# A change to a kernel

A Trainium2 kernel in raw Bass. Each change is traced through the code before it is run; then its result is given, and at the end why.

## The inputs

The reference program's inputs, by name, type and shape:

~~~text
L0_attn_x: float32 [2, 1024, 512]
L0_attn_wq: float32 [512, 512]
L0_attn_bq: float32 [512]
L0_attn_wk: float32 [512, 512]
L0_attn_bk: float32 [512]
L0_attn_wv: float32 [512, 512]
L0_attn_bv: float32 [512]
L0_attn_wo: float32 [512, 512]
L0_attn_bo: float32 [512]
L0_ffn_W_router: float32 [512, 8]
L0_ffn_W_gate: float32 [512, 1376]
L0_ffn_W_up: float32 [512, 1376]
L0_ffn_W_down: float32 [1376, 512]
L0_ffn_sA_gate: float32 [512, 8]
L0_ffn_sB_gate: float32 [8, 1376]
L0_ffn_sA_up: float32 [512, 8]
L0_ffn_sB_up: float32 [8, 1376]
L0_ffn_sA_down: float32 [1376, 8]
L0_ffn_sB_down: float32 [8, 512]
L0_ffn_A_gate: float32 [8, 512, 8]
L0_ffn_B_gate: float32 [8, 8, 1376]
L0_ffn_A_up: float32 [8, 512, 8]
L0_ffn_B_up: float32 [8, 8, 1376]
L0_ffn_A_down: float32 [8, 1376, 8]
L0_ffn_B_down: float32 [8, 8, 512]
L0_ffn_expert_bias: float32 [8]
~~~

## The kernel

This version passes the check below. Parts that the changes do not touch are left out, as marked.

~~~python
import math
from contextlib import ExitStack
import concourse.bass as bass
from concourse import mybir
ALU = mybir.AluOpType
ACT = mybir.ActivationFunctionType
F32 = mybir.dt.float32
F32R = mybir.dt.float32r
P = 128
BATCH, SEQ, D = 2, 1024, 512
TOK = BATCH * SEQ
KD = D // P
TILES = TOK // P
TB = SEQ // P
GT = 4
GN = GT * P
GROUPS = TOK // GN
GB = GROUPS // BATCH
HEADS, DK = 16, 32
HC = P // DK
LO = DK // 2
E, R = 8, 8
TOP_K = 2
ER = E * R
DFF = 1376
FC = -(-DFF // P)
NZ = 2 * ER + 2 * R + E
NV = D + NZ
VA = 3 * P
AUG = DK + 1
UPW = 2 * KD * P
UPB = 2 * 2 * P
UPC = UPW + UPB
DNC = D + ER
DNB = DNC // ER
SHG = P // DK
SHN = -(-FC // SHG)
SH = ER
SL = ER + 2 * R
SH2 = 96
EPS_LN, EPS = 1e-5, 1e-8
RSCALE = 1.0 / R
STAGE2_LOADS = 10
SPLIT_FROM = TILES - 2 * KD
WQ_PART = {SPLIT_FROM + k: k for k in range(KD)}
WO_PART = {SPLIT_FROM + KD + k: k for k in range(KD)}
WO_CHUNK, X3_CHUNK, WQ_CHUNK = 2, 5, 8
ROUTE_STEPS = 10
INPUTS = {
    "x": (TOK, D), "wkT": (P, KD, D), "wvT": (P, KD, D), "wqT": (P, KD, D), "woT": (P, KD, D),
    "bk": (1, D), "bv": (P, KD, DK), "bo": (1, D), "bq": (P, KD), "a_all": (P, KD, NZ), "ebias": (1, E),
    "ffn_up": (P, FC, UPC), "ffn_dn": (P, FC, DNC), "b_dn": (P, 2, D), "sa_dn": (P, SHN, P), "sb_dn": (P, D),
    "ident": (P, P), "headmask": (P, HC), "headcol": (P, KD, DK), "lomask": (P, 1), "headrow": (P, P), "earlier": (1, E, E), "zmask": (P, 1),
}
def program(nc, dram, out, scr_x, scr_z, scr_att):
    ctx = ExitStack()
    with ctx:
        def sem(name):
            return ctx.enter_context(nc.semaphore(name))
        def sb(name, shape, dt=F32):
            return ctx.enter_context(nc.sbuf_tensor(name, shape, dt))
        ident = sb("ident_sb", [P, P])
        wtok = sb("wtok", [P, TILES, E])
        bdn = sb("bdn", [P, 2, D], F32R)
        dn_raw = sb("dn_raw", [P, FC, DNC])
        sb_dn = sb("sb_dn_sb", [P, D])
        kvacc = sb("kvacc", [P, BATCH, KD, AUG])
        kvb = sb("kvb", [P, KD, DK])
        bo_b = sb("bo_b", [P, D])
        bq_c = sb("bq_c", [P, KD])
        nbq = sb("nbq", [P, KD])
        lomask = sb("lomask_sb", [P, 1])
        place = [-(-nc.sbuf_base // 32) * 32]
        def at(name, shape, dt=F32):
            size = 4 * math.prod(shape[1:])
            t = nc.alloc_sbuf_tensor_at(name, shape, dt, offset=place[0])
            place[0] += -(-size // 32) * 32
            assert place[0] <= nc.sbuf_usable_end, (name, place[0])
            return t
        up_at = place[0]
        up_raw = at("up_raw", [P, FC, UPC])
        base = place[0]
        place[0] = up_at + 4 * WO_CHUNK * UPC
        wo_h = at("wo_h", [P, KD, D], F32R)
# ... lines 85 to 119 left out
        place[0] = m_l_at
        w_raw = at("w_raw", [P, 2, KD, D])
        raw_end = place[0]
        place[0] = end_at
# ... lines 124 to 202 left out
        bank = [ctx.enter_context(nc.psum_tensor(f"bank{i}", [P, 512], F32)) for i in range(2)]
        pair = ctx.enter_context(nc.psum_tensor("bank23", [P, 2, 512], F32))
        bank += [pair[:, 0, :], pair[:, 1, :]]
        bank += [ctx.enter_context(nc.psum_tensor(f"bank{i}", [P, 512], F32)) for i in range(4, 8)]
# ... lines 207 to 217 left out
        wv_in = [sem(f"wv_in{k}") for k in range(KD)]
        a_in = sem("a_in")
        bn_done = sem("bn_done")
        dene_done = sem("dene_done")
        wseth_done = sem("wseth_done")
        wsetl_done = sem("wsetl_done")
        xin_in = [sem("xin_even"), sem("xin_odd")]
        ln_stats = sem("ln_stats")
        ln_rstd = sem("ln_rstd")
        ln_done = sem("ln_done")
        xt_ready = sem("xt_ready")
        xth_done = sem("xth_done")
        xtl_done = sem("xtl_done")
        k_ready = sem("k_ready")
        kb_done = sem("kb_done")
        kexp_done = sem("kexp_done")
        kf_done = sem("kf_done")
        va_ready = sem("va_ready")
        va_done = sem("va_done")
        vf_done = sem("vf_done")
        vz_ready = sem("vz_ready")
        zraw_done = sem("zraw_done")
        rexp_done = sem("rexp_done")
        zhi_done = sem("zhi_done")
        zst_done = sem("zst_done")
        kv_ready = sem("kv_ready")
        kvacc_done = sem("kvacc_done")
        zt_ready = sem("zt_ready")
        zt_done = sem("zt_done")
        scr_xd = [sem("scr_x_even"), sem("scr_x_odd")]
        scr_zd = sem("scr_zd")
        route_step = sem("route_step")
        rden1_done = sem("rden1_done")
        score_done = sem("score_done")
        ahead_done = sem("ahead_done")
        rank_done = sem("rank_done")
        sel_done = sem("sel_done")
        route_done = sem("route_done")
        krelu_done = sem("krelu_done")
        vare_done = sem("vare_done")
        s2_in = sem("s2_in")
        nbq_done = sem("nbq_done")
        up_in = sem("up_in")
        up_late_in = sem("up_late_in")
        dn_in = sem("dn_in")
        kvm_done = sem("kvm_done")
        kvt_ready = sem("kvt_ready")
        kvt_h_done = sem("kvt_h_done")
        kvt_l_done = sem("kvt_l_done")
        m_ready = sem("m_ready")
        m_h_done = sem("m_h_done")
        m_l_done = sem("m_l_done")
        woh_done = sem("woh_done")
        wol_done = sem("wol_done")
        wqh_done = sem("wqh_done")
        wql_done = sem("wql_done")
        hrow_done = sem("hrow_done")
        bdnh_done = sem("bdnh_done")
        zd_ready = sem("zd_ready")
        sa_in = sem("sa_in")
        sh_ready = sem("sh_ready")
        dnm_done = sem("dnm_done")
        x3a_in = sem("x3a_in")
        x3_in = sem("x3_in")
        q_ready = sem("q_ready")
        qrelu_done = sem("qrelu_done")
        qmax_done = sem("qmax_done")
        qexp_done = sem("qexp_done")
        q_done = sem("q_done")
        kcur_done = sem("kcur_done")
        den_ready = sem("den_ready")
        rden_done = sem("rden_done")
        rrh_done = sem("rrh_done")
        rr_done = sem("rr_done")
        exp_ready = sem("exp_ready")
        qn_done = sem("qn_done")
        qnh_done = sem("qnh_done")
        qnl_done = sem("qnl_done")
        att_ready = sem("att_ready")
        x3r_in = [sem(f"x3r_in{j}") for j in range(GT)]
        xbo_done = sem("xbo_done")
        att_done = sem("att_done")
        att_out = sem("att_out")
# ... lines 301 to 326 left out
        def wait(eng, s, value):
            if not isinstance(value, int) or value > 0:
                eng.wait_ge(s, value)
        def tiles(eng, body):
            body(0, 0, 0)
            body(1, 0, 1)
            with eng.Fori(0, SPLIT_FROM // 2 - 1) as p:
                body(2 * p + 2, p + 1, 0)
                body(2 * p + 3, p + 1, 1)
            for t in range(SPLIT_FROM, TILES):
                body(t, t // 2, t % 2)
        def behind(t, n):
            return not isinstance(t, int) or t >= n
        def ahead(t, n):
            return not isinstance(t, int) or t + n < TILES
        block = ctx.enter_context(nc.Block())
        @block.sync
        def _(sp):
            def load_x(t, s):
                sp.dma_start(xin[:, s, :], dram["x"][bass.ds(t * P, P), :]).then_inc(xin_in[s], 16)
            load_x(0, 0)
            sp.dma_start(ident[:], dram["ident"]).then_inc(ident_in, 16)
            for k in range(1, KD, 2):
                sp.dma_start(w_raw[:, 0, k], dram["wkT"][:, k]).then_inc(wk_in[k], 16)
            load_x(1, 1)
            for k in range(KD):
                sp.dma_start(w_raw[:, 1, k], dram["wvT"][:, k]).then_inc(wv_in[k], 16)
            sp.dma_start(a_raw[:], dram["a_all"]).then_inc(a_in, 16)
            sp.wait_ge(ln_done, 1)
            load_x(2, 0)
            def x3a_load(j):
                for s in range(2):
                    sp.wait_ge(scr_xd[s], 16 * (j + 1))
                sp.dma_start(x3a[:, bass.ds(j, 1)].rearrange("p t i k n -> p t (i k n)").bitcast(F32), scr_x[:, bass.ds(j, 1)]
                             ).then_inc(x3a_in, 16)
            def x3_load(g):
                sp.dma_start(x3[:].rearrange("p t i k n -> p t (i k n)").bitcast(F32), scr_x[:, bass.ds(g * GT, GT)]
                             ).then_inc(x3_in, 16)
            def store_z(t):
                sp.wait_ge(zt_done, t + 1)
                sp.dma_start(scr_z[:, bass.ds(t, 1)], zt[:].rearrange("p (o k) n -> p o (k n)", o=1).bitcast(F32)
                             ).then_inc(scr_zd, 16)
            def stage1(t, s, more=True):
                if more:
                    sp.wait_ge(ln_done, t + 2)
                    load_x(t + 3, 1 - s)
                sp.wait_ge(xtl_done, t + 1)
                sp.dma_start(scr_x[:, bass.ds(t, 1)], xt[:, s:s + 1].rearrange("p o i k n -> p o (i k n)").bitcast(F32)
                             ).then_inc(scr_xd[s], 16)
            stage1(0, 0)
            for dst, name in ((hmask, "headmask"), (hcol, "headcol"), (hrow_raw, "headrow"), (lomask, "lomask"), (bdn_raw, "b_dn"), (sb_dn, "sb_dn")):
                sp.dma_start(dst[:], dram[name]).then_inc(s2_in, 16)
            sp.dma_start(bv_b[:], dram["bv"]).then_inc(s2_in, 16)
            sp.dma_start(bo_b[:], dram["bo"].to_broadcast([P, D])).then_inc(s2_in, 16)
            sp.wait_ge(wsetl_done, 2 * KD)
            sp.dma_start(w_raw[:, 0], dram["woT"]).then_inc(s2_in, 16)
            sp.dma_start(w_raw[:, 1], dram["wqT"]).then_inc(s2_in, 16)
            def load_up(c, done=up_in):
                sp.dma_start(up_raw[:, bass.ds(c, 1)], dram["ffn_up"][:, bass.ds(c, 1)]).then_inc(done, 16)
            def load_dn(c):
                sp.dma_start(dn_raw[:, bass.ds(c, 1)], dram["ffn_dn"][:, bass.ds(c, 1)]).then_inc(dn_in, 16)
            stage1(1, 1)
            with sp.Fori(0, GT) as p:
                stage1(2 * p + 2, 0)
                store_z(2 * p)
                x3a_load(p)
                load_dn(2 * p)
                stage1(2 * p + 3, 1)
                store_z(2 * p + 1)
                load_dn(2 * p + 1)
            for t in range(2 * GT + 2, TILES):
                stage1(t, t % 2, more=(t + 3 < TILES))
                if t < TILES - 1:
                    store_z(t - 2)
                if t < FC:
                    load_dn(t - 2)
                elif t == FC:
                    load_dn(FC - 2)
                    load_dn(FC - 1)
                elif t < FC + 3:
                    load_up(t - FC - 1)
            sp.wait_ge(k_ready, TILES)
            x3_load(1)
            sp.wait_ge(kf_done, TILES)
            sp.dma_start(sa_dn[:], dram["sa_dn"]).then_inc(sa_in, 16)
            for t in range(TILES - 3, TILES - 1):
                store_z(t)
            def x4_load(g):
                sp.dma_start(x4[:, bass.ds(g % 2, 1)].rearrange("p o t i k n -> p (o t) (i k n)").bitcast(F32),
                             scr_x[:, bass.ds(g * GT, GT)]).then_inc(x4_in, 16)
            def z4_load(g):
                sp.dma_start(z4[:].rearrange("p t k n -> p t (k n)").bitcast(F32), scr_z[:, bass.ds(g * GT, GT)]
                             ).then_inc(z4_in, 16)
            def x3r_load(t, s):
                sp.dma_start(x3r[:, s, :], dram["x"][bass.ds(t * P, P), :]).then_inc(x3r_in[s], 16)
            def att_store(g, more):
                for j in range(GT):
                    t = g * GT + j
                    sp.wait_ge(att_done, t + 1)
                    sp.dma_start(scr_att[bass.ds(t * P, P), :], x3r[:, j, :]).then_inc(att_out, 16)
                if more:
                    sp.wait_ge(att_out, 16 * GT * (g + 1))
                    for j in range(GT):
                        x3r_load((g + 1) * GT + j, j)
            sp.wait_ge(q_ready, KD)
            for c in range(X3_CHUNK, WQ_CHUNK):
                load_up(c)
            sp.wait_ge(bdn_done, 1)
            for j in range(2):
                x3r_load(j, j)
            store_z(TILES - 1)
            sp.wait_ge(scr_zd, 16 * (TILES + 1))
# ... lines 439 to 456 left out
            def res_load(g):
                sp.dma_start(res[:], scr_att[bass.ds(g * GN, GN), :].rearrange("(j p) n -> p j n", p=P)).then_inc(res_in, 16)
            def store(g):
                for j in range(GT):
                    sp.wait_ge(o_done, g * GT + j + 1)
                    sp.dma_start(out[bass.ds((g * GT + j) * P, P), :], res[:, j, :]).then_inc(out_done, 16)
            res_load(0)
            with sp.Fori(0, GROUPS - 1) as g:
                sp.wait_ge(u_ready, g * FC + 1)
                sp.wait_ge(x4_in, 16 * (g + 1))
# ... lines 467 to 475 left out
        def _(pool):
# ... lines 477 to 483 left out
            def rstd_of(t):
                pool.wait_ge(ln_stats, t + 1)
                nc.gpsimd.tensor_tensor(vare[:], mv[:, 1:2], epsln[:], ALU.add).then_inc(vare_done, 1)
                pool.wait_ge(vare_done, t + 2)
                nc.gpsimd.tensor_tensor(rstd[:], vare[:], mhalf[:], ALU.pow).then_inc(ln_rstd, 1)
            tt = nc.gpsimd.tensor_tensor
            def links(t):
                done = 0
                def link(ins):
                    nonlocal done
                    done += 1
                    ins.then_inc(route_step, 1)
                    pool.wait_ge(route_step, t * ROUTE_STEPS + done)
                return link
            def route(t, more=True):
# ... lines 499 to 515 left out
                link(tt(ssum[:, 0:1], ssum[:, 0:1], minus[:], ALU.pow))
                tt(wtok[:, bass.ds(t, 1), :].rearrange("p o e -> p (o e)"), sel[:], ssum[:, 0:1].to_broadcast([P, E]),
                   ALU.mult).then_inc(route_done, 1)
            rstd_of(0)
            pool.wait_ge(wk_in[KD - 1], 16)
            pool.dma_start(bk_b[:], dram["bk"].to_broadcast([P, D])).then_inc(bk_in, 16)
            pool.wait_ge(wv_in[1], 16)
            rstd_of(1)
            pool.dma_start(eb_b[:], dram["ebias"].to_broadcast([P, E])).then_inc(consts_in, 16)
            pool.dma_start(earlier[:].rearrange("p a b -> p (a b)"),
                           dram["earlier"].rearrange("o a b -> o (a b)").to_broadcast([P, E * E])).then_inc(consts_in, 16)
            pool.dma_start(bq_c[:], dram["bq"]).then_inc(consts_in, 16)
            pool.dma_start(zmask[:], dram["zmask"]).then_inc(consts_in, 16)
            rstd_of(2)
            with pool.Fori(0, TILES - 3) as t:
                route(t)
            route(TILES - 3, more=False)
            def key_sums(b):
                pool.wait_ge(kvacc_done, (b + 1) * TB // 2 + 1)
                tt(kcur[:, b], hcol[:], kvacc[:, b, :, DK:AUG].to_broadcast([P, KD, DK]), ALU.mult).then_inc(kcur_done, 1)
            pool.wait_ge(s2_in, 16 * STAGE2_LOADS)
            key_sums(0)
            route(TILES - 2, more=False)
            route(TILES - 1, more=False)
            key_sums(1)
            def residual(g):
                for j in range(GT):
                    pool.wait_ge(x3r_in[j], 16 * (g + 1))
                    nc.gpsimd.tensor_tensor(x3r[:, j, :], x3r[:, j, :], bo_b[:], ALU.add).then_inc(xbo_done, 1)
            def normalised_lo(g, cs=range(KD)):
                for c in cs:
                    pool.wait_ge(qnh_done, g * KD + c + 1)
                    tt(qn_l[:, c, :], qf[g % 2][:, c, :], qn_h[:, c, :].bitcast(F32), ALU.subtract).then_inc(qnl_done, 1)
            for g in range(GROUPS - 1):
                normalised_lo(g)
                residual(g)
            normalised_lo(GROUPS - 1, (0, 1))
            residual(GROUPS - 1)
        @block.scalar
        def _(act):
            def round_to(dst, src):
                return nc.scalar.activation(dst, src, ACT.Copy)
            def tokens_hi(t, s, uses):
                act.wait_ge(xt_ready, t + 1)
                wait(act, scr_xd[s], 16 * uses)
                round_to(xt_h[:, s].rearrange("p k n -> p (k n)"), ps_xt[:]).then_inc(xth_done, 1)
            def lora_out(t):
                act.wait_ge(zt_ready, t + 1)
                act.wait_ge(scr_zd, 16 * (t + 1))
                pst = ps_zt[:, 0:2 * P].rearrange("p (a n) -> p a n", a=2)
                round_to(zt4[:, :, 1], pst)
                round_to(zt4[0:ER, :, 0], pst[0:ER]).then_inc(zhi_done, 1)
            def stage1(t, half, s):
                first = isinstance(t, int) and t == 0
                if ahead(t, 1):
                    tokens_hi(t + 1, 1 - s, half + s)
                act.wait_ge(kb_done, t + 1)
                nc.scalar.activation(krelu[:], kb[:], ACT.Relu, scale=-1.0).then_inc(krelu_done, 1)
                act.wait_ge(krelu_done, t + 1)
                wait(act, kf_done, t)
                nc.scalar.activation(kexp[:], krelu[:], ACT.Exp, scale=-1.0).then_inc(kexp_done, 1)
                act.wait_ge(va_ready, t + 1)
                round_to(vf[:, s, 0:KD - 1, :, 0:DK], ps_va.rearrange("p (k h n) -> p k h n", h=HC, n=DK)).then_inc(va_done, 1)
                if isinstance(t, int) and t in WQ_PART:
                    act.wait_ge(s2_in, 16 * STAGE2_LOADS)
                    round_to(wq_h[:, WQ_PART[t]], w_raw[:, 1, WQ_PART[t]]).then_inc(wqh_done, 1)
                if isinstance(t, int) and t in WO_PART:
                    round_to(wo_h[:, WO_PART[t]], w_raw[:, 0, WO_PART[t]]).then_inc(woh_done, 1)
                act.wait_ge(zraw_done, t + 1)
                round_to(vf[:, s, KD - 1, :, 0:DK], ps_vz[:, 0:P].rearrange("p (h n) -> p h n", n=DK)).then_inc(vf_done, 1)
                nc.scalar.activation(rexp[:], zraw[:, s, NZ - E:], ACT.Exp, scale=-1.0).then_inc(rexp_done, 1)
                if behind(t, 2):
                    lora_out(t - 2)
            act.wait_ge(vare_done, 1)
            for k in range(0, KD, 2):
                act.dma_start(w_raw[:, 0, k], dram["wkT"][:, k]).then_inc(wk_in[k], 16)
            act.sem_inc(scr_zd, 16)
            for k in range(KD):
                act.wait_ge(wk_in[k], 16)
                round_to(wk_h[:, k], w_raw[:, 0, k]).then_inc(wseth_done, 1)
                if k == 1:
                    tokens_hi(0, 0, 0)
            for k in range(KD):
                act.wait_ge(wv_in[k], 16)
                round_to(wv_h[:, k], w_raw[:, 1, k]).then_inc(wseth_done, 1)
            act.wait_ge(a_in, 16)
            for k in range(0, KD, 2):
                round_to(a_h[:, k:k + 2], a_raw[:, k:k + 2]).then_inc(wseth_done, 1)
            tiles(act, stage1)
            def kvt_hi(b):
                act.wait_ge(kvt_ready, b + 1)
                wait(act, m_ready, b * KD)
                round_to(kvt_h[:].rearrange("p k n -> p (k n)"), ps_kvt[:]).then_inc(kvt_h_done, 1)
            def m_hi(b, cs):
                for c in cs:
                    act.wait_ge(m_ready, b * KD + c + 1)
                    round_to(m_h[:, b, c], ps_m[b][c][:]).then_inc(m_h_done, 1)
            def queries(g, cs=range(KD)):
                for c in cs:
                    n = g * KD + c
                    act.wait_ge(q_ready, n + 1)
                    wait(act, q_done, n - 1)
                    nc.scalar.activation(qexp[:, c % 2, :], ps_q[c % 2][:], ACT.Relu, scale=-1.0,
                                         bias=nbq[:, c:c + 1]).then_inc(qrelu_done, 1)
                    nc.scalar.activation(qf[g % 2][:, c, :], ps_q[c % 2][:], ACT.Relu, bias=bq_c[:, c:c + 1]
                                         ).then_inc(qmax_done, 1)
                    act.wait_ge(qrelu_done, n + 1)
                    nc.scalar.activation(qexp[:, c % 2, :], qexp[:, c % 2, :], ACT.Exp, scale=-1.0).then_inc(qexp_done, 1)
            def reciprocal_hi(g):
                act.wait_ge(rden_done, g + 1)
                round_to(rr[:], den[:]).then_inc(rrh_done, 1)
            def normalised_hi(g, cs):
                wait(act, att_ready, g * GT)
                for c in cs:
                    act.wait_ge(qn_done, g * KD + c + 1)
                    round_to(qn_h[:, c, :], qf[g % 2][:, c, :]).then_inc(qnh_done, 1)
            def normalised(g, more=True):
                reciprocal_hi(g)
                normalised_hi(g, (0, 1))
                if more:
                    queries(g + 1, (0,))
                normalised_hi(g, (2, 3))
            def split_up(c, s, through):
                act.wait_ge(u_ready, through + 1)
                round_to(up_h[:, s, :], up_raw[:, bass.ds(c, 1), :].rearrange("p o n -> p (o n)")).then_inc(uph_done, 1)
            kvt_hi(0)
            act.wait_ge(kb_done, TILES)
# ... lines 643 to 670 left out
            def split_dn(c, s, through):
                act.wait_ge(d_done, through + 1)
                round_to(dn_h[:, s], dn_raw[:, bass.ds(c, 1), :].rearrange("p o (b n) -> p (o b) n", n=ER)).then_inc(dnh_done, 1)
            def chunk(n, c, s, first=False, last=False, before=None):
                start = isinstance(n, int) and n == 0
# ... lines 676 to 689 left out
            def lora_down_hi(g):
                act.wait_ge(zw_done, g + 1)
                round_to(zd1[:], zw[:]).then_inc(zdh_done, 1)
                round_to(zd2[0:ER, :], zw[0:ER, :]).then_inc(zdh_done, 1)
            def weights_out(g):
                act.wait_ge(wexp_ready, g + 1)
                round_to(wexp[:], ps_t[:]).then_inc(wexp_done, 1)
            def group(g, before=None):
# ... lines 698 to 703 left out
                if before is None:
                    act.wait_ge(up_late_in, 16 * (FC - WQ_CHUNK))
                with act.Fori(0, (FC - 3) // 2) as i:
                    chunk(n + 2 * i + 2, 2 * i + 2, 0)
                    chunk(n + 2 * i + 3, 2 * i + 3, 1)
# ... lines 709 to 714 left out
            group(0)
            with act.Fori(1, GROUPS) as g:
                group(g, before=g - 1)
            lora_down_hi(GROUPS - 1)
        @block.vector
        def _(dve):
            def sub(dst, a, b):
                return nc.vector.tensor_tensor(dst, a, b.bitcast(F32), ALU.subtract)
            def stats_of(t, s, uses):
                dve.wait_ge(xin_in[s], 16 * (uses + 1))
                nc.vector.bn_stats(stats[:], xin[:, s, :]).then_inc(bn_done, 1)
                dve.wait_ge(bn_done, t + 1)
                wait(dve, ln_done, t)
                nc.vector.memset(spare[:], 0.0)
                nc.vector.bn_aggr(mv[:], stats[:]).then_inc(ln_stats, 1)
            def normalise(t, s):
                dve.wait_ge(ln_rstd, t + 1)
                wait(dve, xt_ready, t)
                nc.vector.tensor_scalar(xn[:], xin[:, s, :], mv[:, 0:1], rstd[:], ALU.subtract, ALU.mult
                                        ).then_inc(ln_done, 1)
            def tokens_lo(t, s):
                dve.wait_ge(xth_done, t + 1)
                sub(xt_l[:, s].rearrange("p k n -> p (k n)"), ps_xt[:], xt_h[:, s].rearrange("p k n -> p (k n)")
                    ).then_inc(xtl_done, 1)
            def key_values(t, pair):
                dve.wait_ge(kv_ready, t + 1)
                acc = kvacc[:, bass.ds(pair // (TB // 2), 1)].rearrange("p o k n -> p (o k n)")
                nc.vector.tensor_tensor(acc, acc, ps_kv[:, 0:KD * AUG], ALU.add).then_inc(kvacc_done, 1)
                dve.wait_ge(kvacc_done, pair + 2)
            def compare(t):
                dve.wait_ge(rden1_done, t + 1)
                nc.vector.reciprocal(score[:], rden1[:]).then_inc(score_done, 1)
                dve.wait_ge(score_done, 2 * t + 1)
                nc.vector.tensor_tensor(biased[:], score[:], eb_b[:], ALU.add).then_inc(score_done, 1)
                dve.wait_ge(score_done, 2 * t + 2)
                other = biased[:].unsqueeze(1).to_broadcast([P, E, E])
                own = biased[:].unsqueeze(2).to_broadcast([P, E, E])
                nc.vector.tensor_tensor(gt[:], other, own, ALU.is_gt)
                nc.vector.tensor_tensor(eq[:], other, own, ALU.is_equal).then_inc(ahead_done, 1)
            def select(t):
                dve.wait_ge(rank_done, t + 1)
                nc.vector.scalar_tensor_tensor(sel[:], rank[:], float(TOP_K), score[:], ALU.is_lt, ALU.mult
                                               ).then_inc(sel_done, 1)
            def lora_weighted(t, s):
                dve.wait_ge(route_done, t + 1)
                wait(dve, zt_ready, t)
                shared = zraw[:, s, 2 * ER:2 * ER + 2 * R].rearrange("p (a o r) -> p a o r", a=2, o=1)
                nc.vector.tensor_scalar(zst[:, :, SH:].rearrange("p a (b c) -> p a b c", c=2 * R)[:, :, 0:3, 0:R],
                                        shared.to_broadcast([P, 2, 3, R]), RSCALE, None, ALU.mult)
                weight = wtok[:, bass.ds(t, 1), :].unsqueeze(3).to_broadcast([P, 1, E, R])
                for a in range(2):
                    last = nc.vector.tensor_tensor(
                        zst[:, a:a + 1, 0:ER].rearrange("p a (e r) -> p a e r", e=E),
                        zraw[:, s, a * ER:(a + 1) * ER].rearrange("p (a e r) -> p a e r", a=1, e=E), weight, ALU.mult)
                last.then_inc(zst_done, 1)
            def lora_lo(t):
                dve.wait_ge(zhi_done, t + 1)
                pst = ps_zt[:, 0:2 * P].rearrange("p (a n) -> p a n", a=2)
                sub(zt4[ER:, :, 0], pst[0:ER], zt4[0:ER, :, 0])
                nc.vector.scalar_tensor_tensor(zt4[ER:, :, 1], zt4[ER:, :, 1].bitcast(F32), zmask[ER:], pst[ER:], ALU.mult, ALU.add
                                               ).then_inc(zt_done, 1)
            def stage1(t, half, s):
                first = isinstance(t, int) and t == 0
                dve.wait_ge(k_ready, t + 1)
                wait(dve, kf_done, t)
                nc.vector.tensor_tensor(kb[:], ps_k[:], bk_b[:], ALU.add).then_inc(kb_done, 1)
                if not first:
                    compare(t - 1)
                if ahead(t, 1):
                    tokens_lo(t + 1, 1 - s)
                if behind(t, 2):
                    lora_weighted(t - 2, s)
                if ahead(t, 2):
                    stats_of(t + 2, s, half + 1)
                if not first:
                    select(t - 1)
                dve.wait_ge(kexp_done, t + 1)
                if s == 0:
                    wait(dve, kv_ready, t)
                nc.vector.scalar_tensor_tensor(kf[:, s, :], kb[:], 0.0, kexp[:], ALU.max, ALU.add).then_inc(kf_done, 1)
                if isinstance(t, int) and t == TILES - 2:
                    heads_of(0)
                if ahead(t, 2):
                    normalise(t + 2, s)
                dve.wait_ge(vz_ready, t + 1)
                if behind(t, 2):
                    dve.wait_ge(zst_done, t - 1)
                nc.vector.tensor_copy(zraw[:, s], ps_z).then_inc(zraw_done, 1)
                if first:
                    dve.wait_ge(consts_in, 64)
                    nc.vector.tensor_scalar(nbq[:], bq_c[:], -1.0, None, ALU.mult).then_inc(nbq_done, 1)
                if s == 0 and not first:
                    key_values(t - 1, half - 1)
                if isinstance(t, int) and t in WQ_PART:
                    k = WQ_PART[t]
                    dve.wait_ge(wqh_done, k + 1)
                    sub(wq_l[:, k], w_raw[:, 1, k], wq_h[:, k]).then_inc(wql_done, 1)
                if isinstance(t, int) and t in WO_PART:
                    k = WO_PART[t]
                    dve.wait_ge(woh_done, k + 1)
                    sub(wo_l[:, k], w_raw[:, 0, k], wo_h[:, k]).then_inc(wol_done, 1)
                if behind(t, 2):
                    lora_lo(t - 2)
            stats_of(0, 0, 0)
            normalise(0, 0)
            for k in range(KD):
                dve.wait_ge(wseth_done, k + 1)
                sub(wk_l[:, k], w_raw[:, 0, k], wk_h[:, k]).then_inc(wsetl_done, 1)
                if k == 1:
                    tokens_lo(0, 0)
            for k in range(KD):
                dve.wait_ge(wseth_done, KD + k + 1)
                sub(wv_l[:, k], w_raw[:, 1, k], wv_h[:, k]).then_inc(wsetl_done, 1)
                if k == 0:
                    stats_of(1, 1, 0)
# ... lines 830 to 836 left out
            def heads_of(b):
                for c in range(KD):
                    nc.vector.scalar_tensor_tensor(kvb[:, c, :], bv_b[:, c, :], kvacc[:, b, c, DK:AUG],
                                                   kvacc[:, b, c, 0:DK], ALU.mult, ALU.add).then_inc(kvb_done, 1)
                dve.wait_ge(kvb_done, (b + 1) * KD)
                nc.vector.tensor_tensor(kvm[:, b].rearrange("p k (h n) -> p k h n", n=DK),
                                        kvb[:].unsqueeze(2).to_broadcast([P, KD, HC, DK]),
                                        hmask[:].unsqueeze(1).unsqueeze(3).to_broadcast([P, KD, HC, DK]), ALU.mult).then_inc(kvm_done, 1)
            tiles(dve, stage1)
            def kvt_lo(b):
                dve.wait_ge(kvt_h_done, b + 1)
                sub(kvt_l[:].rearrange("p k n -> p (k n)"), ps_kvt[:], kvt_h[:].rearrange("p k n -> p (k n)")
                    ).then_inc(kvt_l_done, 1)
            def m_lo(b, cs):
                for c in cs:
                    dve.wait_ge(m_h_done, b * KD + c + 1)
                    sub(m_l[:, b, c], ps_m[b][c][:], m_h[:, b, c]).then_inc(m_l_done, 1)
            def queries(g, cs=range(KD)):
                for c in cs:
                    n = g * KD + c
                    dve.wait_ge(qmax_done, n + 1)
                    dve.wait_ge(qexp_done, n + 1)
                    nc.vector.tensor_tensor(qf[g % 2][:, c, :], qf[g % 2][:, c, :], qexp[:, c % 2, :], ALU.add).then_inc(q_done, 1)
            def attention(g, js, banks=ps_att):
                for j in js:
                    t = g * GT + j
                    dve.wait_ge(att_ready, t + 1)
                    dve.wait_ge(xbo_done, t + 1)
                    nc.vector.tensor_tensor(x3r[:, j, :], x3r[:, j, :], banks[j % 2][:], ALU.add
                                            ).then_inc(att_done, 1)
            def up_rows(c):
                return up_raw[:, bass.ds(c, 1), :].rearrange("p o n -> p (o n)")
            def split_up_w(c, s, nth):
                dve.wait_ge(uph_done, nth)
                return sub(up_l[:, s, :], up_rows(c)[:, 0:UPW], up_h[:, s, 0:UPW])
            def split_up_b(c, s):
                for r0, r1 in ((0, ER), (SH2, P)):
                    rows = up_h[r0:r1, s, UPW:].rearrange("p (a b n) -> p a b n", a=2, b=2)[:, :, 1]
                    last = sub(rows, up_rows(c)[r0:r1, UPW:].rearrange("p (a b n) -> p a b n", a=2, b=2)[:, :, 1], rows)
                return last
            def split_up(c, s, nth):
                split_up_w(c, s, nth)
                split_up_b(c, s).then_inc(upl_done, 1)
            def shared_down(g, n=SHG):
                for i in range(n):
                    c = (g - 1) * SHG + i
                    dve.wait_ge(sh_ready, c + 1)
                    w = dn_raw[:, bass.ds(c, 1), 0:D].rearrange("p o n -> p (o n)")
                    nc.vector.scalar_tensor_tensor(w, ps_sh[i][:], RSCALE, w, ALU.mult, ALU.add).then_inc(dnm_done, 1)
            def reciprocals(g):
                dve.wait_ge(den_ready, g + 1)
                nc.vector.tensor_scalar(den[:], ps_den[:], EPS, None, ALU.add).then_inc(dene_done, 1)
                dve.wait_ge(dene_done, g + 1)
                nc.vector.reciprocal(den[:], den[:]).then_inc(rden_done, 1)
            def reciprocal_lo(g):
                dve.wait_ge(rden_done, g + 1)
                dve.wait_ge(rrh_done, g + 1)
                nc.vector.scalar_tensor_tensor(rr[:], rr[:].bitcast(F32), lomask[:], den[:], ALU.mult, ALU.add
                                               ).then_inc(rr_done, 1)
            def scaled(g, cs):
                for c in cs:
                    dve.wait_ge(exp_ready, g * KD + c + 1)
                    nc.vector.tensor_tensor(qf[g % 2][:, c, :], qf[g % 2][:, c, :], ps_exp[c][:], ALU.mult).then_inc(qn_done, 1)
            def normalised_lo(g, cs):
                for c in cs:
                    dve.wait_ge(qn_done, g * KD + c + 1)
                    dve.wait_ge(qnh_done, g * KD + c + 1)
                    sub(qn_l[:, c, :], qf[g % 2][:, c, :], qn_h[:, c, :]).then_inc(qnl_done, 1)
# ... lines 905 to 954 left out
            def split_dn(c, s, nth):
                dve.wait_ge(dnh_done, nth)
                sub(dn_l[:, s], dn_raw[:, bass.ds(c, 1), :].rearrange("p o (b n) -> p (o b) n", n=ER), dn_h[:, s]
                    ).then_inc(dnl_done, 1)
            def chunk(n, c, s, last=False, due=None):
# ... lines 960 to 972 left out
            def weights_of(g):
                for a in range(2):
                    last = nc.vector.tensor_copy(wcur[:, :, a * ER:(a + 1) * ER].rearrange("p j (e r) -> p j e r", e=E),
                                                 wtok[:, bass.ds(g * GT, GT), :].unsqueeze(3).to_broadcast([P, GT, E, R]))
                last.then_inc(wcur_done, 1)
            def lora_down_weighted(g):
                dve.wait_ge(zd_ready, g + 1)
                dve.wait_ge(wexp_done, g + 1)
                nc.vector.tensor_tensor(zw[:], ps_zd[:], wexp[:], ALU.mult).then_inc(zw_done, 1)
            def lora_down_lo(g):
                dve.wait_ge(zdh_done, 2 * g + 1)
                sub(zd2[ER:2 * ER, :], zw[0:ER, :], zd1[0:ER, :]).then_inc(zdl_done, 1)
            def results(g):
                dve.wait_ge(res_in, 16 * (g + 1))
                for j in range(GT):
                    dve.wait_ge(o_ready, g * GT + j + 1)
                    nc.vector.tensor_tensor(res[:, j, :], res[:, j, :], ps_out[j][:], ALU.add).then_inc(o_done, 1)
            def late_group(g, before=None):
# ... lines 991 to 999 left out
                chunk(n + 1, 1, 1, due=None if before is None else lambda: results(before))
                with dve.Fori(0, (FC - 3) // 2) as i:
                    chunk(n + 2 * i + 2, 2 * i + 2, 0)
                    chunk(n + 2 * i + 3, 2 * i + 3, 1)
# ... lines 1004 to 1010 left out
            late_group(0)
            with dve.Fori(1, GROUPS) as g:
                late_group(g, before=g - 1)
            lora_down_weighted(GROUPS - 1)
# ... lines 1015 to 1017 left out
        def _(pe):
            def product(dst, lhs, rhs, start, stop, **kw):
                (lh, ll), (rh, rl) = lhs, rhs
                nc.tensor.matmul(dst, lh, rh, start=start, stop=False, **kw)
                nc.tensor.matmul(dst, lh, rl, start=False, stop=False, **kw)
                return nc.tensor.matmul(dst, ll, rh, start=False, stop=stop, **kw)
            def tile_of(dst, s, wh, wl, split_before=None, upper=None):
                for k in range(KD):
                    if split_before is not None:
                        pe.wait_ge(wsetl_done, split_before + k + 1)
                    if upper is not None and k == 2:
                        pe.wait_ge(wsetl_done, upper)
                    last = product(dst, (xt_h[:, s, k, :], xt_l[:, s, k, :]), (wh[:, k, :], wl[:, k, :]),
                                   k == 0, k == KD - 1)
                return last
            def transpose_tokens(t):
                pe.wait_ge(ln_done, t + 1)
                wait(pe, xtl_done, t)
                for k in range(KD):
                    last = nc.tensor.transpose(ps_xt[:, k * P:(k + 1) * P], xn[:, k * P:(k + 1) * P], ident[:])
                last.then_inc(xt_ready, 1)
            def keys_by_values(t, pair, s):
                pe.wait_ge(kf_done, t + 1)
                pe.wait_ge(vf_done, t + 1)
                if s == 0:
                    pe.wait_ge(kvacc_done, pair + 1)
                for c in range(KD):
                    for h in range(HC):
                        col = c * P + h * DK
                        last = nc.tensor.matmul(ps_kv[h * DK:(h + 1) * DK, c * AUG:(c + 1) * AUG],
                                                kf[:, s, col:col + DK], vf[:, s, c, h, :],
                                                start=(s == 0 and c == 0), stop=(s == 1), skip_group_check=True)
                last.then_inc(kv_ready, 1)
            def lora_transposed(t):
                pe.wait_ge(zst_done, t + 1)
                wait(pe, zt_done, t)
                for k in range(2):
                    last = nc.tensor.transpose(ps_zt[:, k * P:(k + 1) * P], zst[:, k, :], ident[:])
                last.then_inc(zt_ready, 1)
            def stage1(t, half, s):
                first = isinstance(t, int) and t == 0
                pe.wait_ge(xtl_done, t + 1)
                wait(pe, kb_done, t)
                tile_of(ps_k[:], s, wk_h, wk_l, split_before=0 if first else None).then_inc(k_ready, 1)
                if ahead(t, 1) and not first:
                    transpose_tokens(t + 1)
                if s == 0 and behind(t, 2):
                    keys_by_values(t - 2, half - 1, 0)
                    keys_by_values(t - 1, half - 1, 1)
                wait(pe, va_done, t)
                tile_of(ps_va, s, va_h[:, :, 0:VA], va_l[:, :, 0:VA], split_before=KD if first else None
                        ).then_inc(va_ready, 1)
                if first:
                    transpose_tokens(1)
                wait(pe, vf_done, t)
                if first:
                    pe.wait_ge(wsetl_done, 2 * KD + 1)
                tile_of(ps_vz, s, va_h[:, :, VA:], va_l[:, :, VA:], upper=2 * KD + 2 if first else None
                        ).then_inc(vz_ready, 1)
                if behind(t, 2):
                    lora_transposed(t - 2)
            pe.sem_inc(u_ready, 1)
            pe.sem_inc(d_done, 1)
            def keep_busy(dst, n):
                for _ in range(n):
                    nc.tensor.matmul(dst[:, 0:P], ident[:], ident[:], start=True, stop=True)
# ... lines 1084 to 1086 left out
            keep_busy(ps_t, 4)
            tiles(pe, stage1)
            def kv_transposed(b):
                pe.wait_ge(kvm_done, b + 1)
                wait(pe, kvt_l_done, b)
                for c in range(KD):
                    last = nc.tensor.transpose(ps_kvt[:, c * P:(c + 1) * P], kvm[:, b, c, :], ident[:])
                last.then_inc(kvt_ready, 1)
            def m_of(b):
                pe.wait_ge(kvt_l_done, b + 1)
                pe.wait_ge(wol_done, KD)
                for c in range(KD):
                    product(ps_m[b][c][:], (kvt_h[:, c, :], kvt_l[:, c, :]), (wo_h[:, c, :], wo_l[:, c, :]),
                            True, True).then_inc(m_ready, 1)
# ... lines 1101 to 1116 left out
            def denominators(g):
                pe.wait_ge(kcur_done, g // GB + 1)
                wait(pe, qn_done, (g - 1) * KD + 1)
                pe.wait_ge(q_done, (g + 1) * KD)
                wait(pe, dnm_done, min(g * SHG, FC))
                wait(pe, rden_done, g)
                for c in range(KD):
                    last = nc.tensor.matmul(ps_den[c * DK:(c + 1) * DK, :], kcur[:, g // GB, c, :], qf[g % 2][:, c, :], start=True, stop=True)
                last.then_inc(den_ready, 1)
            def expand(g):
                pe.wait_ge(rr_done, g + 1)
                wait(pe, qn_done, g * KD)
                for c in range(KD):
                    strip = slice(c * DK, (c + 1) * DK)
                    nc.tensor.matmul(ps_exp[c][:], hrow[strip, :], rr[strip, :], start=True, stop=True).then_inc(exp_ready, 1)
            def attention(g, js, banks=ps_att):
                pe.wait_ge(qnl_done, (g + 1) * KD)
                for j in js:
                    t = g * GT + j
                    if j >= 2:
                        pe.wait_ge(att_done, t - 1)
                    for c in range(KD):
                        rhs = [m[:, bass.ds(g // GB, 1), c, :].rearrange("p o n -> p (o n)") for m in (m_h, m_l)]
                        cols = slice(j * P, (j + 1) * P)
                        last = product(banks[j % 2][:], (qn_h[:, c, cols], qn_l[:, c, cols]), rhs, c == 0, c == KD - 1)
                    last.then_inc(att_ready, 1)
            def shared_down(g):
                cs = range((g - 1) * SHG, min(g * SHG, FC))
                pe.wait_ge(s2_in, 16 * STAGE2_LOADS)
                pe.wait_ge(sa_in, 16)
                pe.wait_ge(dn_in, 16 * FC)
                pe.wait_ge(qn_done, g * KD)
                for c in cs:
                    strip = slice(c % SHG * DK, (c % SHG + 1) * DK)
                    nc.tensor.matmul(ps_sh[c % SHG][:], sa_dn[strip, c // SHG, :], sb_dn[strip, :],
                                     start=True, stop=True).then_inc(sh_ready, 1)
            def group3(g, more=True):
                queries(g, (1, 2, 3))
                shared_down(g)
                attention(g - 1, (0, 1))
                denominators(g)
                attention(g - 1, (2, 3))
                expand(g)
                if more:
                    queries(g + 1, (0,))
# ... lines 1162 to 1194 left out
            def gate_or_up(g, n, s, a, first=False):
# ... lines 1196 to 1202 left out
                for k in range(KD):
                    cols = slice((a * KD + k) * P, (a * KD + k + 1) * P)
                    rhs = [x4[:, bass.ds(g % 2, 1), :, i, k, :].rearrange("p o t n -> p (o t) n") for i in range(2)]
                    product(dst[:], (up_h[:, s, cols], up_l[:, s, cols]), rhs, k == 0, False)
                if first:
# ... lines 1208 to 1214 left out
            def gate_up(g, n, s):
                gate_or_up(g, n, s, 0)
                gate_or_up(g, n, s, 1)
            def down(g, n, s, first=False, last=False, final=False):
                def lora_down(first, last):
                    nc.tensor.matmul(ps_zd[:], dn[:, s, DNB - 1].rearrange("p a n -> p (a n)"), hid_h[:, s, :], start=first,
                                     stop=False, skip_group_check=True)
                    return nc.tensor.matmul(ps_zd[0:ER, :], dn_h[:, s, DNB - 1], hid_l[:, s, :], start=False, stop=last,
                                            skip_group_check=True)
# ... lines 1224 to 1229 left out
                for j in range(GT):
                    if final and j == GT - 1:
                        lora_add(g, range(GT - 1))
                    cols = slice(j * P, (j + 1) * P)
                    for i, (h, w) in enumerate(((hid_h, dn_h), (hid_h, dn_l), (hid_l, dn_h))):
                        d = nc.tensor.matmul(ps_out[j][:], h[:, s, cols], w[:, s, 0:DNB - 1], start=(first and i == 0), stop=False,
                                         skip_group_check=True)
# ... lines 1237 to 1239 left out
            def weights_transposed(g):
                pe.wait_ge(wcur_done, g + 1)
                for j in range(GT):
                    last = nc.tensor.transpose(ps_t[:, j * P:(j + 1) * P], wcur[:, j, :], ident[:])
                last.then_inc(wexp_ready, 1)
            def lora_add(g, js=range(GT)):
                pe.wait_ge(zdl_done, g + 1)
                pe.wait_ge(zdh_done, 2 * g + 2)
                for j in js:
                    cols = slice(j * P, (j + 1) * P)
                    nc.tensor.matmul(ps_out[j][:], zd1[:, cols], bdn[:, 0, :], start=False, stop=False,
                                     skip_group_check=True)
                    nc.tensor.matmul(ps_out[j][:], zd2[:, cols], bdn[:, 1, :], start=False, stop=True,
                                     skip_group_check=True).then_inc(o_ready, 1)
            def group(g, before=None, final=False):
# ... lines 1255 to 1268 left out
                down(g, n, 0, first=True)
                with pe.Fori(0, (FC - 3) // 2) as i:
                    gate_up(g, n + 2 * i + 2, 0)
                    down(g, n + 2 * i + 1, 1)
# ... lines 1273 to 1278 left out
            group(0)
            with pe.Fori(1, GROUPS - 1) as g:
                group(g, before=g - 1)
            group(GROUPS - 1, before=GROUPS - 2, final=True)
            lora_add(GROUPS - 1, (GT - 1,))
def kernel(**inputs):
    import numpy as np
    import concourse.bacc as bacc
    from concourse.bass_utils import run_bass_kernel_spmd
    f32 = np.float32
    given = {k.split("_", 2)[2]: np.asarray(v) for k, v in inputs.items() if k.startswith("L0_ffn_")}
    attn = {k.split("_", 2)[2]: np.asarray(v) for k, v in inputs.items() if k.startswith("L0_attn_")}
    def chunked(w):
        return np.ascontiguousarray(w.reshape(-1, P, w.shape[1]).transpose(1, 0, 2))
    def padded(w, rows, cols):
        full = np.zeros((rows, cols), f32)
        full[:w.shape[0], :w.shape[1]] = w
        return full
    def experts_in(a):
        return a.transpose(1, 0, 2).reshape(a.shape[1], ER)
    def experts_out(b):
        return b.reshape(ER, b.shape[2])
    def blocks(b, shared):
        full = np.zeros((P, 2, b.shape[1]), f32)
        full[0:ER, 0] = full[ER:2 * ER, 0] = full[0:ER, 1] = b
        full[SH:SH + R, 1] = full[SL:SL + R, 1] = full[SH2:SH2 + R, 1] = shared
        return full
    wide = FC * P
    ffn_up = np.zeros((P, FC, UPC), f32)
    for a, side in enumerate(("gate", "up")):
        w = chunked(padded(given[f"W_{side}"], D, wide)).reshape(P, KD, FC, P).transpose(0, 2, 1, 3)
        ffn_up[:, :, a * KD * P:(a + 1) * KD * P] = w.reshape(P, FC, KD * P)
# ... lines 1311 to 1333 left out
    arrays = {
        "x": attn["x"].reshape(TOK, D),
        "wkT": chunked(attn["wk"].T), "wvT": chunked(attn["wv"].T),
        "wqT": chunked(attn["wq"].T), "woT": chunked(attn["wo"].T),
        "bk": attn["bk"].reshape(1, D), "bv": np.repeat(attn["bv"].reshape(KD, HC, 1, DK), DK, axis=2).reshape(KD, P, DK).transpose(1, 0, 2), "bo": attn["bo"].reshape(1, D),
        "bq": attn["bq"].reshape(KD, P).T,
        "a_all": chunked(a_all), "ebias": given["expert_bias"].reshape(1, E),
        "ffn_up": ffn_up, "ffn_dn": chunked(padded(ffn_dn, wide, DNC)),
        "b_dn": np.tile(experts_out(given["B_down"])[None], (2, 1, 1)).reshape(P, 1, D).repeat(2, axis=1),
# ... lines 1343 to 1347 left out
    nc = bacc.Bacc("TRN2", target_bir_lowering=False, num_devices=1)
    dram, feeds = {}, {}
    for name, shape in INPUTS.items():
        feeds[f"in_{name}"] = np.ascontiguousarray(arrays[name])
        assert feeds[f"in_{name}"].shape == shape
        dram[name] = nc.dram_tensor(f"in_{name}", shape, F32, kind="ExternalInput").ap()
    out = nc.dram_tensor("out_0", (TOK, D), F32, kind="ExternalOutput").ap()
    scr_x = nc.dram_tensor("scr_x", (P, TILES, 2 * KD * P), F32, kind="Internal").ap()
    scr_z = nc.dram_tensor("scr_z", (P, TILES, 4 * P), F32, kind="Internal").ap()
    scr_att = nc.dram_tensor("scr_att", (TOK, D), F32, kind="Internal").ap()
    program(nc, dram, out, scr_x, scr_z, scr_att)
    r = run_bass_kernel_spmd(nc, [feeds], core_ids=[0])
    return r.results[0]["out_0"].reshape(BATCH, SEQ, D)
~~~

## The check

Each version is built for the chip and then run in the instruction-level simulator with its race detector on. The run must end, and the outputs must be finite and agree with the reference within bounds. A version can fail by a data race, a semaphore race, a deadlock, NaN or inf, wrong values, a read of memory that it has not written, or a refusal by the build. The simulator fills memory that was never written with NaN and refuses most reads of bytes that still belong to an earlier tile.

## Change 1, to the kernel above

~~~diff
--- before.py
+++ after.py
@@ -40,7 +40,7 @@
 SH2 = 96
 EPS_LN, EPS = 1e-5, 1e-8
 RSCALE = 1.0 / R
-STAGE2_LOADS = 10
+STAGE2_LOADS = 8
 SPLIT_FROM = TILES - 2 * KD
 WQ_PART = {SPLIT_FROM + k: k for k in range(KD)}
 WO_PART = {SPLIT_FROM + KD + k: k for k in range(KD)}
@@ -256,6 +256,8 @@
         krelu_done = sem("krelu_done")
         vare_done = sem("vare_done")
         s2_in = sem("s2_in")
+        wq_in = sem("wq_in")
+        wo_in = sem("wo_in")
         nbq_done = sem("nbq_done")
         up_in = sem("up_in")
         up_late_in = sem("up_late_in")
@@ -374,19 +376,19 @@
                 sp.dma_start(scr_x[:, bass.ds(t, 1)], xt[:, s:s + 1].rearrange("p o i k n -> p o (i k n)").bitcast(F32)
                              ).then_inc(scr_xd[s], 16)
             stage1(0, 0)
+            stage1(1, 1)
             for dst, name in ((hmask, "headmask"), (hcol, "headcol"), (hrow_raw, "headrow"), (lomask, "lomask"), (bdn_raw, "b_dn"), (sb_dn, "sb_dn")):
                 sp.dma_start(dst[:], dram[name]).then_inc(s2_in, 16)
             sp.dma_start(bv_b[:], dram["bv"]).then_inc(s2_in, 16)
             sp.dma_start(bo_b[:], dram["bo"].to_broadcast([P, D])).then_inc(s2_in, 16)
             sp.wait_ge(wsetl_done, 2 * KD)
-            sp.dma_start(w_raw[:, 0], dram["woT"]).then_inc(s2_in, 16)
-            sp.dma_start(w_raw[:, 1], dram["wqT"]).then_inc(s2_in, 16)
             def load_up(c, done=up_in):
                 sp.dma_start(up_raw[:, bass.ds(c, 1)], dram["ffn_up"][:, bass.ds(c, 1)]).then_inc(done, 16)
             def load_dn(c):
                 sp.dma_start(dn_raw[:, bass.ds(c, 1)], dram["ffn_dn"][:, bass.ds(c, 1)]).then_inc(dn_in, 16)
-            stage1(1, 1)
-            with sp.Fori(0, GT) as p:
+            with sp.Fori(0, KD) as p:
+                sp.dma_start(w_raw[:, 1, bass.ds(p, 1)], dram["wqT"][:, bass.ds(p, 1)]).then_inc(wq_in, 16)
+                sp.dma_start(w_raw[:, 0, bass.ds(p, 1)], dram["woT"][:, bass.ds(p, 1)]).then_inc(wo_in, 16)
                 stage1(2 * p + 2, 0)
                 store_z(2 * p)
                 x3a_load(p)
@@ -577,9 +579,10 @@
                 act.wait_ge(va_ready, t + 1)
                 round_to(vf[:, s, 0:KD - 1, :, 0:DK], ps_va.rearrange("p (k h n) -> p k h n", h=HC, n=DK)).then_inc(va_done, 1)
                 if isinstance(t, int) and t in WQ_PART:
-                    act.wait_ge(s2_in, 16 * STAGE2_LOADS)
+                    act.wait_ge(wq_in, 16 * KD)
                     round_to(wq_h[:, WQ_PART[t]], w_raw[:, 1, WQ_PART[t]]).then_inc(wqh_done, 1)
                 if isinstance(t, int) and t in WO_PART:
+                    act.wait_ge(wo_in, 16 * KD)
                     round_to(wo_h[:, WO_PART[t]], w_raw[:, 0, WO_PART[t]]).then_inc(woh_done, 1)
                 act.wait_ge(zraw_done, t + 1)
                 round_to(vf[:, s, KD - 1, :, 0:DK], ps_vz[:, 0:P].rearrange("p (h n) -> p h n", n=DK)).then_inc(vf_done, 1)
~~~

### Trace

1. The diff, hunk by hunk.
   - `STAGE2_LOADS` goes from 10 to 8.
   - Two semaphores are added, `wq_in` and `wo_in`.
   - On SP, `stage1(1, 1)` moves ahead of the eight `s2_in` loads and ahead of `sp.wait_ge(wsetl_done, 2 * KD)`. The two whole loads into `w_raw` (woT into half 0, wqT into half 1) go. Each trip of the `Fori`, now `Fori(0, KD)`, loads one slice of each half, on `wq_in` and `wo_in`.
   - On ScalarE, the wq split waits `wq_in` 64 instead of `s2_in` 160, and the wo split gains a wait of `wo_in` 64.

2. Count of `s2_in`. The `for dst, name` loop issues six loads, then come `bv_b` and `bo_b`, which makes eight, so 128. Printed waiters at `16 * STAGE2_LOADS` are Pool before `key_sums(0)` and PE in `shared_down`. Both ask for the full total of 128, which only all eight loads can reach. The count agrees.

3. Count of `wq_in` and `wo_in`. `GT` is 4 and `KD` is 512/128 = 4, so the loop still makes four trips. Each semaphore reaches 64, and each waiter asks for 64. Several DMAs share one semaphore, but the wait is for the total, so no partial fill can meet it. This closes.

4. Shapes. `w_raw[:, 1, bass.ds(p, 1)]` is [128, 1, 512], and `dram["wqT"][:, bass.ds(p, 1)]` is [128, 1, 512]. The last dimension is contiguous, both sides are F32, and the issuer is SP. Slices p = 0..3 cover k = 0..3 of each half, which are the slices that `WQ_PART` and `WO_PART` read. Legal and complete.

5. Can the new writes to `w_raw` meet old readers? wk and wv raw are read by ScalarE in `round_to(wk_h...)` and by VectorE in `sub(wk_l...)`. The eighth `wsetl_done` follows all eight subtractions, each of which waited for its `wseth_done`. The wait `sp.wait_ge(wsetl_done, 2 * KD)` still stands before the loop, so these pairs are ordered. The overlay of `w_raw` with other buffers is partly left out. Its live range now starts later than before and ends at the same reads, so nothing printed adds a conflict there.

6. Does moving `stage1(1, 1)` forward block SP? It waits `ln_done` 3 and `xtl_done` 2. `ln_done` 3 is `normalise(2, 0)` in VectorE `stage1(0)`. It needs `kexp_done` 1 and `ln_rstd` 3, and the latter comes from Pool `rstd_of(2)`. `xtl_done` 2 is `tokens_lo(1)` in the same stage, which needs PE `transpose_tokens(1)`, issued in PE `stage1(0)`. None of these printed lines waits for `s2_in` or `w_raw` contents beyond wk and wv. No cycle.

7. Does ScalarE at t = 8 wait for a load that SP cannot reach? Trip 3 issues its slices before `stage1(8, 0)`. To get there SP finishes trip 2: `stage1(7, 1)` needs `ln_done` 9 (normalise(8) in VectorE stage 6) and `xtl_done` 8 (stage 6); `store_z(5)` needs `zt_done` 6, at the end of VectorE stage 7; `x3a_load(2)` needs `scr_xd` 48 on both parities, tiles 0..5. All of these precede ScalarE's wait in stage 8. ScalarE's own share of stage 7, `lora_out(5)`, also precedes it. No deadlock; at worst ScalarE waits for the slices.

8. What did the replaced wait carry besides wq? In the old code ScalarE at t = 8 waited `s2_in` 160, that is, all ten loads, among them `hmask` and `bv_b`. VectorE at t = 8 then did `dve.wait_ge(wqh_done, k + 1)`, so it inherited that completion. Question: does any VectorE reader of those small buffers rely on it?

9. `heads_of(0)` runs in VectorE `stage1` when `t == TILES - 2`, t = 14. It reads `bv_b[:, c, :]`, then `hmask[:]`. Its only own wait is `kvb_done`. The lines before it in `stage1(14)` wait `k_ready`, `kf_done`, `rden1_done` 14, `score_done`, `xth_done`, `route_done` 13, `zt_ready`, `xin_in`, `rank_done` 14 and `kexp_done` 15. None is `s2_in`.

10. Transitive paths to `s2_in`. Pool waits it after `route(TILES - 3)`, which is route 13. `rank_done` 14 comes from route 13 and so precedes that Pool wait; `sel` 14 and `route_done` 13 do too. `kcur_done`, which follows the wait, is not awaited by VectorE in these lines. ScalarE now waits `wq_in` and `wo_in` in its stage-1 loop, not `s2_in`. PE's printed `s2_in` wait is in `shared_down`, after the token tiles. SP never waits `s2_in`. So no printed semaphore chain carries the eight loads to VectorE at t = 14.

11. Could the left-out VectorE lines 830 to 836 hold an `s2_in` wait? They run before `tiles(dve, stage1)`. The `s2_in` loads are now issued after SP's `ln_done` 3, which VectorE produces only in `stage1(0)`. A wait there for the full 128 would hang instead, so it cannot rescue the change.

12. Does the queue order help, since the wq slices are issued later on SP than `bv_b` and `hmask`? The Trainium skill's DMA engines page says completion is not FIFO per issuing engine, and that a later DMA reaching its full count says nothing for the engines it does not use. It does describe the semaphore write as ordered after earlier writes of the same SDMA engine. These 128-partition transfers may each use all sixteen, so on silicon the bytes have probably landed. That rests on transfer shapes; the ordering the page gives a kernel author is the DMA's own completion semaphore. No wait on `s2_in` separates the write of `bv_b` or `hmask` from VectorE's read.

13. Other readers of the small loads. `hcol` in `key_sums` and `bo_b` in `residual` follow Pool's wait. `sb_dn` on PE follows its wait. Readers of `hrow_raw`, `lomask` and `bdn_raw` are partly left out; `lomask` in `reciprocal_lo` comes after `den_ready`, whose `denominators` needs `kcur_done`, so it follows Pool's wait.

14. Weighing. Counts, shapes, the reuse of `w_raw` and progress all close. The fault left is the unordered pair: SP's DMA writes of `bv_b` and `hmask` against VectorE's `heads_of(0)` at t = 14, whose only link was the removed `s2_in` wait on ScalarE. Values would most likely be right in time, since the loads are issued many tiles earlier, so the race detector should be what objects. The remaining doubt is whether the same-queue order counts as an order.

Verdict before the run: it fails with a data race (chance of passing: 17 in 100).

### Result

The version passed the check. It also gave the right result on a Trainium2 chip.

## Why change 1 passed

A near version deadlocked:

~~~text
DeadlockException: Deadlock detected!
simulate(): machine quiescent with 37 timeline(s) still parked — deadlock:
  core 0 I-1641: parked on SemWait { wait: SyncWait { sync_type: semaphore, id: 167, ant_name: Some("wqh_done"), wait_mode: sem_ge_imm, wait_value: Some(1), wait_reg: None }, receive_overhead_ns: 7 }
  core 0 I-2894: parked on SemWait { wait: SyncWait { sync_type: semaphore, id: 130, ant_name: Some("vf_done"), wait_mode: sem_ge_imm, wait_value: Some(9), wait_reg: None }, receive_overhead_ns: 29 }
[cut]
~~~

From that version to this one:

~~~diff
--- before.py
+++ after.py
@@ -257,5 +257,6 @@
         vare_done = sem("vare_done")
         s2_in = sem("s2_in")
-        wqo_in = sem("wqo_in")
+        wq_in = sem("wq_in")
+        wo_in = sem("wo_in")
         nbq_done = sem("nbq_done")
         up_in = sem("up_in")
@@ -387,4 +388,6 @@
                 sp.dma_start(dn_raw[:, bass.ds(c, 1)], dram["ffn_dn"][:, bass.ds(c, 1)]).then_inc(dn_in, 16)
             with sp.Fori(0, KD) as p:
+                sp.dma_start(w_raw[:, 1, bass.ds(p, 1)], dram["wqT"][:, bass.ds(p, 1)]).then_inc(wq_in, 16)
+                sp.dma_start(w_raw[:, 0, bass.ds(p, 1)], dram["woT"][:, bass.ds(p, 1)]).then_inc(wo_in, 16)
                 stage1(2 * p + 2, 0)
                 store_z(2 * p)
@@ -394,6 +397,4 @@
                 store_z(2 * p + 1)
                 load_dn(2 * p + 1)
-                for i, name in enumerate(("woT", "wqT")):
-                    sp.dma_start(w_raw[:, i, bass.ds(p, 1)], dram[name][:, bass.ds(p, 1)]).then_inc(wqo_in, 16)
             for t in range(2 * GT + 2, TILES):
                 stage1(t, t % 2, more=(t + 3 < TILES))
@@ -579,7 +580,8 @@
                 round_to(vf[:, s, 0:KD - 1, :, 0:DK], ps_va.rearrange("p (k h n) -> p k h n", h=HC, n=DK)).then_inc(va_done, 1)
                 if isinstance(t, int) and t in WQ_PART:
-                    act.wait_ge(wqo_in, 16 * 2 * KD)
+                    act.wait_ge(wq_in, 16 * KD)
                     round_to(wq_h[:, WQ_PART[t]], w_raw[:, 1, WQ_PART[t]]).then_inc(wqh_done, 1)
                 if isinstance(t, int) and t in WO_PART:
+                    act.wait_ge(wo_in, 16 * KD)
                     round_to(wo_h[:, WO_PART[t]], w_raw[:, 0, WO_PART[t]]).then_inc(woh_done, 1)
                 act.wait_ge(zraw_done, t + 1)
~~~

Two of the printed places could have broken.

The first is progress. The near version put the slices after `store_z(2 * p + 1)`. In its last trip, p = 3, SP must first pass `store_z(2 * p)`, that is `zt_done` 7. That increment comes from `lora_lo(6)`, at the end of VectorE's `stage1(8)`, behind `dve.wait_ge(wqh_done, k + 1)`. ScalarE raises `wqh_done` only after `wqo_in` reaches 128, which needs that trip's slices: a cycle. I-1641, parked on `wqh_done` 1, fits VectorE there; I-2894, on `vf_done` 9, is likely PE at t = 9, held up by ScalarE.

Here the loads open the trip. SP needs only trip 2, whose `store_z(5)` asks `zt_done` 6, from `stage1(7)`. The loads' place is what prevents the cycle.

The second is `heads_of(0)` reading `bv_b` and `hmask`. The likely protection is `act.wait_ge(wq_in, 16 * KD)`, passed to VectorE by `wqh_done`. The Trainium skill's DMA page says an increment lands after every earlier write of that SDMA engine. Outer dimensions of 128 on both sides give sixteen engines to the small loads and to the later slices. The message does not test this chain. The chip run returned the right result.

The trace in hindsight. Step 12 stopped short at "That rests on transfer shapes", which is true but was left unchecked. The shapes are printed: `"headmask": (P, HC)`, `"bv": (P, KD, DK)`, `"wqT": (P, KD, D)`. Each has 128 outermost, so each uses sixteen engines by the skill's rule for k. The caveat about unused engines therefore does not apply, and a full wait on a later slice covers the earlier loads. Step 10 looked only for waits on `s2_in`, so it missed this order.

Step 9 also lists `xin_in` at t = 14, but `ahead(14, 2)` is false; and it leaves out `kv_ready` 14, which `s == 0` adds. The last such wait is `stats_of(15)` at t = 13. It is a second, direct link: `load_x(15, 1)` is issued on SP well after the eight loads and also spans 128 partitions. By the same order, step 10's "no printed semaphore chain" and step 14's "only link" are false, and so is the verdict's data race that rests on them.

Step 7 was right, and it closed the hang the near version shows, though without noting that one `store_z` is the whole margin.

To carry over. When a wait on a group of DMAs is replaced by a wait on later DMAs, work out k for both from the printed shapes: if one engine issues both in that order and both use all sixteen SDMA engines, the later full count also covers the earlier writes. When loads move within a loop, check which store's wait precedes the last one and whether its producer sits behind the consumer of those loads.
